# A change to a kernel

A Trainium2 kernel in raw Bass. Each change is traced through the code before it is run; then its result is given, and at the end why.

## The kernel

This version passes the check below. Parts that the changes do not touch are left out, as marked.

~~~python
import concourse.bass as bass
from concourse import mybir
from contextlib import ExitStack
FP32 = mybir.dt.float32
BF16 = mybir.dt.bfloat16
F16 = mybir.dt.float16
I32 = mybir.dt.int32
ALU = mybir.AluOpType
ACT = mybir.ActivationFunctionType
AX = mybir.AxisListType.X
RMAX = bass.bass_isa.ReduceOp.max
RADD = bass.bass_isa.ReduceOp.add
C = 96
KE = 4
H = 32
P = 128
TILE = 128
SUP = 4
ES = TILE * SUP
W = P - C
CH = 512
CT = CH // P
PARTS = 3
KR = PARTS * PARTS * KE
EPS = 1e-5
SPILL = 6
GT = 21
# ... lines 28 to 33 stand in the diff
        self.N, self.E = n, e
        self.NCH = -(-(n + W) // CH)
        self.NP = self.NCH * CH
        self.NT = self.NP // P
        self.SV = -(-e // ES)
        self.S = -(-self.SV // (2 * SPILL)) * 2 * SPILL
        self.EP = self.S * ES
# ... lines 41 to 48 stand in the diff
        self.sem, self.ahead = handle, ahead
    def start(self, engine):
        engine.sem_inc(self.sem, self.ahead)
    def at(self, item):
        return item + (1 + self.ahead)
class Turns:
# ... lines 55 to 57 left out
    def earlier(self, i, k, n):
        return i + (k - n) // self.unroll, (k - n) % self.unroll
    def absent(self, i, k):
        return isinstance(i, int) and not 0 <= self.unroll * i + k < self.count
    def run(self, engine, step, lag):
        for k in range(self.count + lag):
            step(k // self.unroll, k % self.unroll)
def gnn_kernel(nc, d, a, out):
    N, E, NP, NT, NCH, SV, S, EP, T = d.N, d.E, d.NP, d.NT, d.NCH, d.SV, d.S, d.EP, d.T
    NG, TD = d.NG, d.TD
    ctx = ExitStack()
    with ctx:
        ctx.enter_context(nc.allow_non_contiguous_dma(reason="short rows of node tables and parameters"))
        def sb(name, shape, dt=FP32):
            return ctx.enter_context(nc.sbuf_tensor(name, shape, dt))
        stage_sems = []
        def sem(name):
            stage_sems.append(nc.alloc_semaphore(name))
            return stage_sems[-1]
        def signal(name, ahead):
            return Signal(sem(name), ahead)
# ... lines 79 to 89 left out
        t_tab = dram("t_tab", (NP, H))
# ... lines 91 to 96 left out
        sT = sb("sT", [P, max(NP, (NT + 1) * (C + 1), 6 * S)])
        nf = sb("nf", [P, max(NP, T + NT * C)])
        src_i = sb("src_i", [P, T], I32)
        dstrel = sb("dstrel", [P, S, SUP])
        winid = sb("winid", [P, S])
        base_i = sb("base_i", [1, S], I32)
        ident = sb("ident", [P, P])
        iota_p = sb("iota_p", [P, P])
        iota_w = iota_p[:, 0:W]
# ... lines 106 to 113 left out
        zrow = sb("zrow", [1, C])
# ... lines 115 to 127 left out
        nstat = sb("nstat", [C, NCH, 6])
# ... lines 129 to 133 left out
        w1 = sb("w1", [C, 3, H])
        w2 = sb("w2", [H + 1, C])
        wc = sb("wc", [C + 1, H + 1])
        trep = sb("trep", [C, P])
        gbuf = sb("gbuf", [P, 4, SUP, C])
        idxb = sb("idxb", [P, 4, SUP], I32)
        lhs = sb("lhs", [P, 2, ES])
        rhs = sb("rhs", [P, 2, C])
        pre = sb("pre", [P, 2, SUP, C])
        msg = sb("msg", [P, 2, SUP, C + 1])
# ... lines 144 to 149 stand in the diff
        rk = x_flat[0:KR, 0:2 * ES].bitcast(BF16).rearrange("p (b s e) -> p b s e", b=2, e=ES)
        dstbc = x_flat[:, 0:2 * ES].bitcast(I32).rearrange("p (b e) -> p b e", e=ES)
        dst_i = nf[:, 0:T].bitcast(I32)
        sum_sq = nf[:, T:T + NT * C].rearrange("p (t c) -> p t c", c=C)
        nodes = Turns(NCH, 4, N // CH)
        NPC = 4 * nodes.loops
        AC = KE * EP // P // NPC
        araw = sT[:, 0:2 * AC].rearrange("p (b f) -> p b f", b=2)
        ares = sT[:, 2 * AC:6 * AC].rearrange("p (b f) -> p b f", b=4)
        parts = sT[:, 6 * AC:6 * AC + PARTS * 2 * AC].bitcast(BF16).rearrange("p (j b f) -> p j b f", j=PARTS, b=4)
# ... lines 160 to 191 left out
        dflat = dstrel[:, :, :].rearrange("p s t -> p (s t)")
# ... lines 193 to 202 left out
        with nc.Block() as block:
            @block.sync
            def _(sp):
                sp.dma_start(dst_i[:, :], a["dst"]).then_inc(l_dst, 16)
                sp.dma_start(we_f, a["W_edge"]).then_inc(l_we, 16)
                sp.dma_start(gbase_i[:, :], dst_tiles.rearrange("o (g e) -> o g e", e=GT * TILE)[:, :, 0]).then_inc(l_gb, 16)
                sp.dma_start(gt_i, dst_tiles.rearrange("o (g j e) -> j (o g) e", j=GT, e=TILE)[:, :, 0]).then_inc(l_gb, 16)
                for h in range(2):
                    sp.dma_start(x_all[:, h * NH:(h + 1) * NH, :], a["x"][:, h * NH:(h + 1) * NH, :]).then_inc(l_x[h], 16)
                sp.dma_start(src_i[:, :], a["src"]).then_inc(l_src, 16)
# ... lines 213 to 238 left out
            def _(g):
# ... lines 240 to 242 left out
                g.affine_select(out=ident[:, :], in_=ident[:, :], compare_op=ALU.not_equal, fill=1.0,
                                base=0, pattern=[[-1, P]], channel_multiplier=1).then_inc(c_pool, 1)
# ... lines 245 to 249 left out
                g.memset(zrow[:, :], 0.0).then_inc(c_pool, 1)
                g.memset(eps[:, :], EPS).then_inc(c_pool, 1)
                g.memset(msg[:, :, :, C:C + 1], 1.0).then_inc(c_pool, 1)
                g.memset(acc[:, 2:SUP, :], 0.0).then_inc(c_pool, 1)
# ... lines 254 to 259 left out
                g.memset(limits[:, 0:1], float(W - 1)).then_inc(c_pool, 1)
                g.memset(limits[:, 2:3], float(SLOT - 1)).then_inc(c_pool, 1)
                g.memset(limits[:, 4:5], float(P - 1)).then_inc(c_pool, 1)
                g.affine_select(out=rep_g, in_=rep_g, compare_op=ALU.is_ge, fill=0.0,
                                base=0, pattern=[[1, P]], channel_multiplier=-SLOT).then_inc(c_pool, 1)
                g.wait_ge(c_pool, 18)
                g.affine_select(out=rep_g, in_=rep_g, compare_op=ALU.is_ge, fill=0.0,
                                base=SLOT - 1, pattern=[[-1, P]], channel_multiplier=SLOT).then_inc(c_pool, 1)
                for h in range(2):
                    t = slice(h * NH, (h + 1) * NH)
                    g.wait_ge(mean_ok, h + 1)
                    g.tensor_tensor(x_all[:, t, :], x_all[:, t, :], mean[:, t].unsqueeze(2).to_broadcast([P, NH, C]),
                                    ALU.subtract).then_inc(centred, 1)
# ... lines 273 to 275 left out
            def _(pe):
# ... lines 277 to 286 left out
                pe.matmul(bank[0][:, 0:NG + 1], rep_g, gt_f, start=True, stop=True).then_inc(gb_mm, 1)
            @block.vector
            def _(dve):
# ... lines 290 to 314 left out
                dve.tensor_reduce(flag_f[:, 0:1], dflat, AX, ALU.max).then_inc(viol_ok, 1)
                dve.tensor_reduce(flag_f[:, 1:2], dflat, AX, ALU.min, negate=True).then_inc(viol_ok, 1)
                dve.wait_ge(l_gb, 32)
                dve.tensor_scalar(rep_g[0:1, :], rep_g[0:1, :], -1.0, None, ALU.add).then_inc(gb_ok, 1)
                dve.tensor_copy(gt_f[:, 0:NG], gt_i).then_inc(gb_ok, 1)
# ... lines 320 to 335 left out
                for h in range(2):
                    t = slice(h * NH, (h + 1) * NH)
                    dve.wait_ge(squared, h + 1)
                    dve.tensor_reduce(rstd[:, t], sum_sq[:, t, :], AX, ALU.add).then_inc(var_ok, 1)
# ... lines 340 to 387 left out
        def piece_part0(act, i, k):
# ... lines 389 to 393 left out
            act.activation(parts[:, 0, k, :], araw[:, k % 2, :], ACT.Copy).then_inc(split_0.sem, 1)
        def piece_rest1(g, i, k):
# ... lines 396 to 400 left out
            g.tensor_tensor(ares[:, k, :], araw[:, k % 2, :], parts[:, 0, k, :], ALU.subtract).then_inc(rest_1.sem, 1)
        def piece_part1(act, i, k):
# ... lines 403 to 405 left out
            act.activation(parts[:, 1, k, :], ares[:, k, :], ACT.Copy).then_inc(split_1.sem, 1)
        def piece_rest2(g, i, k):
# ... lines 408 to 411 left out
            g.tensor_tensor(ares[:, k, :], ares[:, k, :], parts[:, 1, k, :], ALU.subtract).then_inc(rest_2.sem, 1)
        def piece_part2(act, i, k):
# ... lines 414 to 416 left out
            act.activation(parts[:, 2, k, :], ares[:, k, :], ACT.Copy).then_inc(split_2.sem, 1)
        def piece_store(sp, i, k):
# ... lines 419 to 423 left out
            for j in range(PARTS):
                sp.dma_start(attr_out[j][c], parts[:, j, k, :]).then_inc(o_parts[k % 2], 16)
# ... lines 426 to 447 left out
        def node_copy(act, i, k):
# ... lines 449 to 453 left out
            act.activation(lhs[0:C, k % 2, :], bank[k % 2][0:C, :], ACT.Copy).then_inc(n_hT.sem, 1)
# ... lines 455 to 489 left out
        def node_stats(dve, i, k):
# ... lines 491 to 493 left out
            cols = min(CH, N - c * CH) if isinstance(i, int) else CH
            if cols > 0:
                dve.wait_ge(n_nf.sem, n_nf.at(c))
                dve.bn_stats(nstat[:, c, :], nf[0:C, bass.ds(c * CH, cols)]).then_inc(n_stat, 1)
# ... lines 498 to 511 left out
        with nc.Block() as block:
            @block.vector
            def _(dve):
                n_a.start(dve)
                n_b.start(dve)
                def step(i, k):
# ... lines 518 to 537 left out
            def _(g):
                rest_1.start(g)
                def step(i, k):
# ... lines 541 to 544 left out
            def _(pe):
                n_tr.start(pe)
                n_ab.start(pe)
                def step(i, k):
# ... lines 549 to 552 left out
            def _(act):
# ... lines 554 to 556 left out
                def step(i, k):
# ... lines 558 to 566 left out
            def _(sp):
                n_out.start(sp)
                o_split.start(sp)
                def step(i, k):
# ... lines 571 to 576 left out
                sp.dma_start(a_tab[N:N + 1, :], negrow[:, :]).then_inc(o_pad, 16)
# ... lines 578 to 600 left out
        with nc.Block() as block:
            def load_rows(sp, i, q):
# ... lines 603 to 605 left out
                for j in range(PARTS):
                    r = j * PARTS * KE
                    sp.dma_start(ek[r:r + PARTS * KE, b, :, :].rearrange("p s e -> p (s e)"),
                                 attr_rows[:, bass.ds((i * EG + q * HG) * ES, HG * ES)]).then_inc(e_land[b], 16)
            def spill_indices(act, i, j):
                n = NX * i + j
                act.wait_ge(x_out.sem, x_out.at(n - NX))
                act.activation(idxb[:, j, :], src_i[:, bass.ds(n * (SPILL * SUP) + (SPILL - 1) * SUP, SUP)],
                               ACT.Copy).then_inc(x_idx.sem, 1)
            def spill_gather(g, i, j):
# ... lines 616 to 619 left out
                for t in range(SUP):
                    g.indirect_dma_start(gbuf[:, j, t, :], None, a_tab[:, :],
                                         bass.IndirectOffsetOnAxis(ap=idxb[:, j, t:t + 1], axis=0)).then_inc(x_land[j], 16)
            def spill_store(sp, i, j):
                sp.wait_ge(x_land[j], i * (16 * SUP) + 16 * SUP)
# ... lines 625 to 696 left out
            def stats(dve, i, k, cols):
                if k % 2 == 0:
                    dve.wait_ge(e_relu.sem, e_relu.at(i * (EG // 2) + k // 2))
                dve.bn_stats(estat[:, i * EG + k, :],
                             er[:, (k // 2) % 3, (k % 2) * ES:(k % 2) * ES + cols]).then_inc(e_stat.sem, 1)
            @block.vector
            def _(dve):
# ... lines 704 to 709 left out
                dve.wait_ge(e_stat.sem, e_stat.at(SV - 1))
                dve.bn_aggr(agg2[:, 0:2], sT[0:C, 0:SV * 6]).then_inc(e_v, 1)
# ... lines 712 to 732 left out
        MT = 2 * SPILL
# ... lines 734 to 757 left out
        KW = HI * SLOT
        HB = KW // 2
        NE = d.NE
# ... lines 761 to 765 left out
        rel_e = x_flat[:, X1:X2].bitcast(BF16)[:, 0:NE * GT].rearrange("p (n j) -> p n j", j=GT)
# ... lines 767 to 776 left out
        NEB = (NE + 1) // 2
        dst_e = dflat[:, 0:TD].rearrange("p (g j) -> p g j", j=GT)
# ... lines 779 to 801 left out
        def copy_indices(act, i, k):
# ... lines 803 to 805 left out
            act.activation(idxb[:, k % 4, :], src_i[:, bass.ds((MT * i + k) * SUP, SUP)], ACT.Copy).then_inc(idx_ok.sem, 1)
        def gather(g, i, k):
# ... lines 808 to 812 left out
            for t in range(SUP):
                g.indirect_dma_start(gbuf[:, k % 4, t, :], None, a_tab[:, :],
                                     bass.IndirectOffsetOnAxis(ap=idxb[:, k % 4, t:t + 1], axis=0)).then_inc(g_land[k % 4], 16)
# ... lines 816 to 833 left out
        def load_targets(sp, i, k):
# ... lines 835 to 838 left out
            sp.dma_start(dstbc[C:P, k % 2, :],
                         a["dst_row"][:, bass.ds((MT * i + k) * ES, ES)].partition_broadcast(W)).then_inc(d_land[k % 2], 16)
        def load_window(sp, i, k):
            if msgs.absent(i, k):
                return
            base = sp.value_load(base_i[:, bass.ds(MT * i + k, 1)], min_val=0, max_val=N - 1)
            sp.wait_ge(w_ok.sem, w_ok.at(MT * i + k - 2))
            sp.sem_inc(turn, 1)
            sp.dma_start(wraw[C:P, k % 2, :], b_tab[bass.ds(base, W), :]).then_inc(w_land[k % 2], 16)
        def window_rows(dve, i, k):
# ... lines 849 to 852 left out
            dve.tensor_tensor(rhs[C:P, k % 2, :], wraw[C:P, k % 2, :], cstb[C:P, :], ALU.add).then_inc(w_ok.sem, 1)
# ... lines 854 to 866 left out
        def onehot_T(dve, i, k):
# ... lines 868 to 871 left out
            dve.tensor_scalar(lhs[C:P, k % 2, :], dstbc[C:P, k % 2, :], winid[C:P, bass.ds(MT * i + k, 1)],
                              None, ALU.is_equal).then_inc(ohT_ok.sem, 1)
        def onehot(dve, i, k):
# ... lines 875 to 877 left out
            dve.tensor_tensor(oh[:, k % 4, :, :], iota_w.unsqueeze(1).to_broadcast([P, SUP, W]),
                              dstrel[:, bass.ds(MT * i + k, 1), :].rearrange("p s t -> p (s t)").unsqueeze(2).to_broadcast([P, SUP, W]),
                              ALU.is_equal).then_inc(oh_ok.sem, 1)
# ... lines 881 to 891 left out
        def add_gathered(dve, i, k):
# ... lines 893 to 900 left out
            dve.tensor_tensor(pre[:, k % 2, :, :], ps_m(k), gbuf[:, k % 4, :, :], ALU.add).then_inc(m_pre.sem, 1)
# ... lines 902 to 908 left out
        def square(act, i, k):
# ... lines 910 to 913 left out
            act.activation(sq[:, k % 2, :, :], msg[:, k % 2, :, 0:C], ACT.Square).then_inc(m_sq.sem, 1)
        def accumulate(dve, i, k):
# ... lines 916 to 919 left out
            dve.tensor_tensor(acc[:, :, :], acc[:, :, :], sq[:, k % 2, :, :], ALU.add).then_inc(m_acc.sem, 1)
# ... lines 921 to 943 left out
        def add_window(dve, i, k):
            if msgs.absent(i, k):
                return
            base = dve.value_load(base_i[:, bass.ds(MT * i + k, 1)], min_val=0, max_val=N - 1)
            dve.wait_ge(f_mm.sem, f_mm.at(MT * i + k))
            dve.wait_ge(s_add.sem, s_add.at(MT * i + k - 1))
            cols = sT[0:C + 1, bass.ds(base, W)]
            dve.tensor_tensor(cols, cols, ps_f(k), ALU.add).then_inc(s_add.sem, 1)
# ... lines 952 to 969 left out
        def early_onehots(dve, k):
# ... lines 971 to 977 left out
            dve.tensor_scalar(low_e[:, n % 2, :], iota_le, lows[:, e % 2, j:j + 1], None, ALU.is_equal).then_inc(n_oh, 1)
# ... lines 979 to 989 left out
        def early_keep(act, k, b):
# ... lines 991 to 997 left out
            act.activation(stage[:, b * (HI // 2):(b + 1) * (HI // 2), j * SLOT:(j + 1) * SLOT],
                           bank[7][:, 0:HB].rearrange("p (h s) -> p h s", s=SLOT), ACT.Copy).then_inc(n_ok, 1)
        def early_store(act, k):
# ... lines 1001 to 1004 left out
            act.wait_ge(n_ok, 2 * GT * (e + 1))
# ... lines 1006 to 1020 left out
        def general_pass(tag, messages):
# ... lines 1022 to 1042 left out
            with nc.Block() as block:
                @block.sync
                def _(sp):
# ... lines 1046 to 1049 left out
                    with sp.Fori(0, SV * SUP) as t:
                        sp.dma_start(y_is, a["src"][:, bass.ds(t, 1)]).then_inc(y_load[0], 16)
                        sp.dma_start(y_id, a["dst"][:, bass.ds(t, 1)]).then_inc(y_load[1], 16)
                        sp.dma_start(y_drow, a["dst_row"][:, bass.ds(t * TILE, TILE)].partition_broadcast(P)).then_inc(y_load[2], 16)
                        if messages:
                            for j in range(PARTS):
                                r = j * PARTS * KE
                                sp.dma_start(rk[r:r + PARTS * KE, 0, 0, 0:TILE],
                                             attr_rows[:, bass.ds(t * TILE, TILE)]).then_inc(y_load[3 + j], 16)
                        sp.wait_ge(y_scat, t * 16 + 16)
                        sp.sem_inc(turn, 1)
                    with sp.Fori(0, NT) as t:
                        sp.dma_start(y_gs, s_tab[bass.ds(t * P, P), :]).then_inc(z_load, 16)
# ... lines 1063 to 1065 left out
                def _(g):
# ... lines 1067 to 1074 left out
                    with g.Fori(0, SV * SUP) as t:
                        wait_loads(g, t)
                        g.sem_inc(turn, 1)
                        def gather_rows(j, to, tab, idx):
                            g.indirect_dma_start(to, None, tab[:, :],
                                                 bass.IndirectOffsetOnAxis(ap=idx, axis=0)).then_inc(y_gath[j], 16)
# ... lines 1081 to 1086 left out
                        g.indirect_dma_start(s_tab[:, :], bass.IndirectOffsetOnAxis(ap=y_iw, axis=0), y_gs, None).then_inc(y_scat, 16)
                @block.vector
                def _(dve):
# ... lines 1090 to 1118 left out
                    if not messages:
                        with dve.Fori(0, NT) as t:
                            dve.wait_ge(z_tr, t + 1)
                            node_cols = sT[0:H, bass.ds(t * P, P)]
                            dve.tensor_tensor(node_cols, node_cols, bank[0][0:H, 0:P], ALU.add).then_inc(z_copy, 1)
# ... lines 1124 to 1139 left out
                def _(act):
                    if messages:
                        with act.Fori(0, SV * SUP) as t:
# ... lines 1143 to 1148 left out
                            act.activation(sq[:, 0, 0, :], y_msg[:, 0:C], ACT.Square).then_inc(y_act, 1)
                        with act.Fori(0, NT) as t:
                            act.wait_ge(z_tr, t + 1)
                            act.activation(sT[0:C + 1, bass.ds(t * P, P)], bank[0][0:C + 1, 0:P],
                                           ACT.Copy).then_inc(z_copy, 1)
        windowed = nc.values_load(flag_i[:, :], min_val=0, max_val=1)
        m0 = sem("m0")
        with nc.If(windowed):
            with nc.Block() as block:
                @block.gpsimd
                def _(g):
                    g.iota(iota_e, [[1, KW]], base=0, channel_multiplier=0,
                           allow_small_or_imprecise_dtypes=True).then_inc(n_iota, 1)
                    def step(i, k):
                        gather(g, i, k)
                    msgs.run(g, step, 0)
                @block.sync
                def _(sp):
                    def step(i, k):
# ... lines 1168 to 1171 left out
                    msgs.run(sp, step, 0)
                @block.tensor
                def _(pe):
                    for x in (r_mm, m_mm, s_mm, f_mm):
                        x.start(pe)
                    pe.wait_ge(sel_ok, 1)
# ... lines 1178 to 1184 stand in the diff
                        edge_product(pe, i, k)
                        early_counts(pe, MT * i + k - 1, 1)
                        message_product(pe, *msgs.earlier(i, k, 1))
                        sum_edges(pe, *msgs.earlier(i, k, 2))
                        early_counts(pe, MT * i + k, 0)
                        fold_blocks(pe, *msgs.earlier(i, k, 4))
                    msgs.run(pe, step, 4)
                @block.scalar
                def _(act):
                    for x in (r_ok, m_ok, m_sq, d_ok):
                        x.start(act)
                    def step(i, k):
                        copy_indices(act, i, k)
                        edge_relu(act, *msgs.earlier(i, k, 2))
                        early_keep(act, MT * i + k - 3, 1)
                        early_store(act, MT * i + k - 3)
                        message_relu(act, *msgs.earlier(i, k, 3))
                        early_keep(act, MT * i + k - 2, 0)
                        square(act, *msgs.earlier(i, k, 3))
                        keep_blocks(act, *msgs.earlier(i, k, 4))
                    msgs.run(act, step, 4)
                    act.wait_ge(o_adj, 32 * NE)
                @block.vector
                def _(dve):
                    dve.memset(sT[:, 0:NP], 0.0).then_inc(m0, 1)
                    dve.memset(acc[:, :, :], 0.0).then_inc(m0, 1)
                    dve.tensor_reduce(sel, ident[:, :].rearrange("p (t w) -> p w t", w=W), AX, ALU.add).then_inc(sel_ok, 1)
                    dve.wait_ge(m0, 2)
                    dve.wait_ge(n_iota, 1)
                    dve.tensor_copy(iota_ke, iota_e).then_inc(n_rel, 1)
                    dve.wait_ge(n_rel, 1)
                    dve.tensor_copy(iota_le, iota_p[:, :])
# ... lines 1217 to 1223 stand in the diff
                    early_keys(dve, 0)
                    early_onehots(dve, 0)
                    for x in (ohT_ok, w_ok, m_pre, m_acc, s_add):
                        x.start(dve)
                    def step(i, k):
# ... lines 1229 to 1231 left out
                        add_window(dve, *msgs.earlier(i, k, 5))
                        add_gathered(dve, *msgs.earlier(i, k, 1))
                        early_keys(dve, MT * i + k + 1)
                        early_onehots(dve, MT * i + k + 1)
                        accumulate(dve, *msgs.earlier(i, k, 2))
                    msgs.run(dve, step, 5)
# ... lines 1238 to 1243 left out
        u_cols = [g_flat[0:C + 1, 2 * CH:3 * CH], oh[0:C + 1, :, :, :].rearrange("p k t w -> p (k t w)")]
# ... lines 1245 to 1248 left out
        PADS = SV * ES - E
# ... lines 1250 to 1255 left out
        layer = Turns(NCH, 2)
# ... lines 1257 to 1260 left out
        p_deg = signal("p_deg", 2)
# ... lines 1262 to 1271 left out
        p_col = signal("p_col", 2)
        p_hid = signal("p_hid", 2)
        p_own = signal("p_own", 2)
        p_t = signal("p_t", 2)
        o_res = sem("o_res")
        o_zero = sem("o_zero")
        l_w5 = sem("l_w5")
# ... lines 1279 to 1287 stand in the diff
            return slice(c * CT, (c + 1) * CT)
# ... lines 1289 to 1295 stand in the diff
            return bank[6 + k][:, 0:CT * H].rearrange("p (t f) -> p t f", f=H)
        def layer_v1(act, i, k):
            if layer.absent(i, k):
                return
# ... lines 1300 to 1304 left out
        def layer_v(dve, i, k):
            if layer.absent(i, k):
# ... lines 1307 to 1310 left out
            dve.scalar_tensor_tensor(lhs[0:C + 1, k, :], sT[0:C + 1, chunk(c)], smc[:, :], v1_sb[:, k, :],
                                     ALU.mult, ALU.add).then_inc(p_v.sem, 1)
        def layer_product(pe, i, k):
            if layer.absent(i, k):
# ... lines 1315 to 1318 left out
            pe.wait_ge(p_deg.sem, p_deg.at(c - 2))
# ... lines 1320 to 1322 left out
        def layer_mean(dve, i, k):
            if layer.absent(i, k):
# ... lines 1325 to 1328 left out
            dve.tensor_tensor(xs, xs, ps_mixed(k)[:, :, 0:C], ALU.add).then_inc(p_x1.sem, 1)
            dve.wait_ge(p_x1.sem, p_x1.at(c))
            dve.tensor_reduce(mean[:, cols(c)], xs, AX, ALU.add).then_inc(p_mean, 1)
            dve.wait_ge(p_mean, c * 2 + 1)
            dve.tensor_scalar(mean[:, cols(c)], mean[:, cols(c)], 1.0 / C, None, ALU.mult).then_inc(p_mean, 1)
        def layer_degree(act, i, k):
# ... lines 1335 to 1338 left out
            act.activation(sdeg[:, cols(c)].unsqueeze(2), ps_mixed(k)[:, :, C:C + 1], ACT.Sqrt,
                           bias=ones[:, 0:1]).then_inc(p_deg.sem, 1)
        def layer_centre(g, i, k):
# ... lines 1342 to 1345 left out
            g.tensor_tensor(h2_all[:, cols(c), :], x_all[:, cols(c), :],
                            mean[:, cols(c)].unsqueeze(2).to_broadcast([P, CT, C]), ALU.subtract).then_inc(p_c.sem, 1)
        def layer_square(act, i, k):
# ... lines 1349 to 1353 left out
            act.activation(sq[:, k, :, :], h2_all[:, cols(c), :], ACT.Square).then_inc(p_sq.sem, 1)
        def layer_variance(dve, i, k):
# ... lines 1356 to 1359 left out
            dve.tensor_reduce(rstd[:, cols(c)], sq[:, k, :, :], AX, ALU.add).then_inc(p_var.sem, 1)
        def layer_std(act, i, k):
# ... lines 1362 to 1365 left out
            act.activation(rstd[:, cols(c)], rstd[:, cols(c)], ACT.Sqrt, bias=eps[:, :], scale=1.0 / C).then_inc(p_std.sem, 1)
        def layer_h2(dve, i, k):
# ... lines 1368 to 1370 left out
            dve.wait_ge(p_deg.sem, p_deg.at(c))
            dve.wait_ge(p_std.sem, p_std.at(c))
            dve.reciprocal(dinv[:, cols(c)], sdeg[:, cols(c)])
            dve.reciprocal(rstd[:, cols(c)], rstd[:, cols(c)]).then_inc(p_rec.sem, 1)
# ... lines 1375 to 1378 left out
        def layer_rows(g, i, k):
# ... lines 1380 to 1384 left out
            g.tensor_tensor(u_rows[:, k, :, 0:C], h2_all[:, cols(c), :],
                            dinv[:, cols(c)].unsqueeze(2).to_broadcast([P, CT, C]), ALU.mult)
            g.tensor_copy(u_rows[:, k, :, C:C + 1], sdeg[:, cols(c)].unsqueeze(2)).then_inc(p_u.sem, 1)
            g.tensor_tensor(x_all[:, cols(c), :], x_all[:, cols(c), :], h2_all[:, cols(c), :], ALU.add).then_inc(p_res.sem, 1)
        def layer_turn(pe, i, k):
            if layer.absent(i, k):
# ... lines 1391 to 1393 left out
            pe.wait_ge(p_col.sem, p_col.at(c - 2))
# ... lines 1395 to 1397 left out
        def layer_cols(act, i, k):
            if layer.absent(i, k):
# ... lines 1400 to 1402 left out
            act.wait_ge(p_hid.sem, p_hid.at(c - 2))
            act.activation(u_cols[k], bank[2 + k][0:C + 1, :], ACT.Copy).then_inc(p_col.sem, 1)
        def layer_hidden(pe, i, k):
            if layer.absent(i, k):
                return
            c = 2 * i + k
# ... lines 1409 to 1414 stand in the diff
            mine = tiles_of(c)
            pe.matmul(bank[6 + k][:, P:P + len(mine)], ones[0:1, :], dflat[0:1, mine.start:mine.stop],
                      start=True, stop=True).then_inc(p_hid.sem, 1)
        def layer_own(act, i, k):
            if layer.absent(i, k):
                return
# ... lines 1421 to 1431 stand in the diff
            hi, rest = hi_i[:, 0:len(mine)], t_rest[:, k, :, :]
# ... lines 1433 to 1442 stand in the diff
            dve.tensor_tensor(key_f[:, tiles], key_f[:, tiles], bank[6 + k][:, P:P + len(mine)], ALU.subtract).then_inc(q_t, 1)
            after(5)
            dve.tensor_tensor(parts[2], rest, parts[1], ALU.subtract).then_inc(q_t, 1)
            after(6)
            dve.scalar_tensor_tensor(key_f[:, tiles], hi, float(SLOT), key_f[:, tiles], ALU.mult, ALU.add).then_inc(q_t, 1)
            after(8)
            dve.tensor_copy(lo_f[:, tiles], src_i[:, tiles]).then_inc(p_t.sem, 1)
        def layer_store(sp, i, k):
            if layer.absent(i, k):
# ... lines 1452 to 1454 left out
            sp.dma_start(resid[:, cols(c), :], x_all[:, cols(c), :]).then_inc(o_res, 16)
        with nc.Block() as block:
            @block.sync
            def _(sp):
# ... lines 1459 to 1469 stand in the diff
                n = [0]
                def link(ins):
                    n[0] += 1
                    ins.then_inc(q_v, 1)
# ... lines 1474 to 1476 left out
                link(dve.tensor_reduce(col(TMP0), sT[0:C, 0:N], AX, ALU.add))
# ... lines 1478 to 1480 left out
                link(dve.scalar_tensor_tensor(col(TMP2), bank[7][0:C, 0:1], 1.0 / E, col(TMP1), ALU.mult, ALU.subtract))
# ... lines 1482 to 1488 left out
                dve.tensor_tensor(tm_l[:, C:C + 1], par[:, T_MSG:T_MSG + 1], col(TMP2), ALU.subtract).then_inc(q_lhs, 1)
# ... lines 1490 to 1492 left out
                last = sT[C:C + 1, N - 1:N]
                link(dve.tensor_scalar(last, last, -float(PADS), None, ALU.add))
# ... lines 1495 to 1499 left out
                def step(i, k):
                    layer_v(dve, i, k)
                    layer_mean(dve, *layer.earlier(i, k, 1))
                    layer_variance(dve, *layer.earlier(i, k, 2))
                    layer_h2(dve, *layer.earlier(i, k, 3))
                    layer_t(dve, *layer.earlier(i, k, 7))
                layer.run(dve, step, 7)
            @block.tensor
            def _(pe):
                for t in range(SUP):
                    ins = pe.matmul(bank[7][0:C, 0:1], acc[:, t, :], ones[:, 0:1], start=(t == 0), stop=(t == SUP - 1))
# ... lines 1511 to 1514 left out
                for j in range(3):
                    ins = pe.matmul(bank[5][0:C, 0:H], wgT[:, j, :], w1[:, j, :], start=(j == 0), stop=(j == 2))
                ins.then_inc(wc_mm, 1)
                for x in (p_mm, p_tr, p_hid):
                    x.start(pe)
                def step(i, k):
                    layer_product(pe, i, k)
                    layer_turn(pe, *layer.earlier(i, k, 4))
                    layer_hidden(pe, *layer.earlier(i, k, 6))
                layer.run(pe, step, 6)
            @block.scalar
            def _(act):
                act.wait_ge(q_row, 1)
                act.activation(aff[:, TMP3:TMP3 + 1], aff[:, TMP2:TMP2 + 1], ACT.Sqrt, bias=eps[0:C, :]).then_inc(q_std, 1)
# ... lines 1529 to 1535 stand in the diff
                    layer_square(act, *layer.earlier(i, k, 2))
                    layer_std(act, *layer.earlier(i, k, 3))
# ... lines 1538 to 1543 stand in the diff
                g.dma_start(wgT[:, :, :], a["W_gcn_T"].rearrange("(j p) c -> p j c", p=C)).then_inc(l_w5, 16)
                g.dma_start(w1[:, :, :], a["W1"].rearrange("(j p) h -> p j h", p=C)).then_inc(l_w5, 16)
                g.dma_start(w2[0:H, :], a["W2"]).then_inc(l_w5, 16)
                g.dma_start(w2[H:H + 1, :], a["b2"]).then_inc(l_w5, 16)
                g.dma_start(wc[C:C + 1, 0:H], a["b1"]).then_inc(l_w5, 16)
                g.wait_ge(l_w5, 16 * 5)
                def step(i, k):
                    layer_centre(g, i, k)
                    layer_rows(g, *layer.earlier(i, k, 2))
                layer.run(g, step, 2)
        end_stage()
        ND = d.ND
        AB = HI * P // 2
        N1 = NT * C // 2 + AB
        X6 = AB + 3 * HB
        X7 = X6 + 3 * P // 2
        X8 = X7 + HB
# ... lines 1561 to 1567 left out
        part = pre[:, :, 0, 0:H]
        o_slot = oh[:, 0:2, :, :].rearrange("p b t w -> p b (t w)")
# ... lines 1570 to 1579 left out
        a_ok = sem("a_ok")
        b_mm = sem("b_mm")
        b_sum = sem("b_sum")
        w_mm = sem("w_mm")
        w_add = sem("w_add")
        h_land = sem("h_land")
        h_mm = sem("h_mm")
        h_sum = sem("h_sum")
# ... lines 1588 to 1593 stand in the diff
            return psum[:, (n % 3) * 1024:(n % 3) * 1024 + 1024].rearrange("p (b f) -> p b f", b=2)[:, :, 0:HB]
        def edge_onehots(dve, n):
            col = d.late[n // GT] * GT + n % GT
            if n >= 3:
                dve.wait_ge(a_mm, n - 2)
            dve.tensor_scalar(o_key[:, n % 3, :], iota_k, key_f[:, col:col + 1], None, ALU.is_equal)
            dve.tensor_scalar(o_lo[:, n % 3, :], iota_l, lo_f[:, col:col + 1], None, ALU.is_equal).then_inc(e_oh, 1)
        def tile_counts(pe, n):
# ... lines 1602 to 1607 stand in the diff
            ins.then_inc(a_mm, 1)
        def keep_counts(act, n):
            w, j = n // GT, n % GT
            act.wait_ge(a_mm, n + 1)
            if j == 0 and w >= 2:
                act.wait_ge(b_mm, w - 1)
            act.activation(adj[w % 2][:, :, j * SLOT:(j + 1) * SLOT].rearrange("p (b h) s -> p b h s", b=2),
                           ps_a(n).rearrange("p b (h s) -> p b h s", s=SLOT), ACT.Copy).then_inc(a_ok, 1)
        def group_sums(pe, w, q):
            if q == 0:
                if w == 0:
                    pe.wait_ge(a_zero, 2)
                pe.wait_ge(a_ok, GT * (w + 1))
                if w >= 1:
                    pe.wait_ge(w_add, w)
            for h in share(HI, GT - BJ, q):
                ins = pe.matmul(bank[6][:, 0:C], adj[w % 2][:, h, :], t3[:, h, :], start=(h == 0), stop=(h == HI - 1))
            if q == GT - BJ - 1:
# ... lines 1626 to 1638 left out
        def early_sums(pe, e, q):
            if q == 0:
                if e == 0:
                    pe.wait_ge(h_zero, 4)
                pe.wait_ge(h_land, 64 * (e + 1))
                if e >= 1:
                    pe.wait_ge(hw_add, e)
            for h in share(HI, 2 * GT, q):
                ins = pe.matmul(bank[7][:, 0:C], early_block(h), t3[:, h, :], start=(h == 0), stop=(h == HI - 1))
            if q == 2 * GT - 1:
                ins.then_inc(h_mm, 1)
        def sums_of(early):
            return (bank[7], 1, h_mm, h_sum, hw_mm, hw_add, d.early) if early else (bank[6], 0, b_mm, b_sum, w_mm, w_add, d.late)
        def group_parts(dve, n, early):
            ps, k, mm, summed, placed, added, groups = sums_of(early)
            g = groups[n]
            dve.wait_ge(mm, n + 1)
            dve.tensor_reduce(part[:, k, :], ps[:, 0:C].rearrange("p (i c) -> p c i", i=PARTS), AX, ALU.add).then_inc(summed, 1)
            dve.tensor_scalar(o_slot[:, k, :], iota_p[:, :], grel[:, g:g + 1], None, ALU.is_equal).then_inc(summed, 1)
        def group_place(pe, n, early):
# ... lines 1659 to 1673 stand in the diff
            with nc.Block() as block:
                @block.sync
                def _(sp):
                    for e in range(NE):
                        early_load(sp, e)
                @block.gpsimd
                def _(g):
                    g.iota(iota_f, [[1, KW]], base=0, channel_multiplier=0,
                           allow_small_or_imprecise_dtypes=True).then_inc(k_iota, 1)
                    for n, home in homes:
                        g.memset(home[:, n * QS // 2:n * QS // 2 + 1], 0.0).then_inc(h_zero, 1)
# ... lines 1685 to 1704 stand in the diff
                        keep_counts(act, n)
                @block.vector
                def _(dve):
                    dve.wait_ge(k_iota, 1)
# ... lines 1709 to 1726 stand in the diff
            y_tab = sem("y_tab")
            with nc.Block() as block:
                @block.vector
                def _(dve):
                    dve.tensor_tensor(t_all, t3[:, :, 0:H], t3[:, :, H:2 * H], ALU.add).then_inc(y_sum, 1)
                    dve.wait_ge(y_sum, 1)
                    dve.tensor_tensor(t_all, t_all, t3[:, :, 2 * H:3 * H], ALU.add).then_inc(y_sum, 1)
                @block.sync
                def _(sp):
                    sp.wait_ge(y_sum, 2)
                    sp.dma_start(t_tab.rearrange("(t p) f -> p t f", p=P), t_all).then_inc(y_tab, 16)
# ... lines 1738 to 1740 left out
        z_sb = g_flat[0:H + 1, 0:2 * CH].rearrange("p (b n) -> p b n", b=2)
        o_sb = sq
        final = Turns(NCH, 2)
        RC = 5
        l_res = [sem(f"l_res{q}") for q in range(NCH // RC)]
# ... lines 1746 to 1750 left out
        def final_relu(act, i, k):
# ... lines 1752 to 1755 left out
            act.activation(z_sb[:, k, :], sT[0:H + 1, chunk(c)], ACT.Relu).then_inc(f_zr.sem, 1)
# ... lines 1757 to 1779 left out
        def final_store(sp, i, k):
# ... lines 1781 to 1784 left out
            sp.dma_start(out[:, cols(c), :], o_sb[:, k, :, :]).then_inc(o_out[k], 16)
# ... lines 1786 to 1790 left out
        with nc.Block() as block:
            @block.tensor
            def _(pe):
                f_o.start(pe)
                def step(i, k):
# ... lines 1796 to 1798 left out
            def _(act):
                f_zr.start(act)
                def step(i, k):
# ... lines 1802 to 1804 left out
            def _(dve):
                f_out.start(dve)
                def step(i, k):
# ... lines 1808 to 1810 left out
            def _(sp):
# ... lines 1812 to 1815 left out
                def step(i, k):
# ... lines 1817 to 1867 left out
~~~

## The check

Each version is built for the chip and then run in the instruction-level simulator with its race detector on. The run must end, and the outputs must be finite and agree with the reference within bounds. A version can fail by a data race, a semaphore race, a deadlock, NaN or inf, wrong values, a read of memory that it has not written, or a refusal by the build. The simulator fills memory that was never written with NaN and refuses most reads of bytes that still belong to an earlier tile. The race detector takes semaphore waits and drains, with what follows from them, as order. Queue order serves between TensorE's matmuls and transposes, except in the row-tile case below; on another engine it does not order a compute instruction's write after an earlier compute instruction's read, whatever the distance. It also counts as data races, when nothing orders them, two engines on one PSUM bank and 32-partition quadrant, reads included; two matmuls from different row tiles of one tiling mode into one bank and quadrant; and two Pool instructions in which different Q7 cores both read or both write the same 16 partitions, the cores being counted from each operand's start partition. A wait on an engine's compute instruction covers its earlier compute instructions. Most reads of SBUF or PSUM bytes last written under another tensor's name are refused, padding included.

## Change 1, to the kernel above

~~~diff
--- before.py
+++ after.py
@@ -28,6 +28,8 @@
 SLOT = 6
 QS = GT * SLOT
 EARLY = 26
+TAIL = 42
+TR = 4
 NEG = -1e30
 class Dims:
     def __init__(self, n, e):
@@ -41,8 +43,12 @@
         self.T = self.S * SUP
         self.NG = -(-self.SV * SUP // GT)
         self.TD = GT * self.NG
-        self.early = [g for g in range(4, self.NG, 5)][:self.SV // EARLY]
-        self.late = [g for g in range(self.NG) if g not in self.early]
+        self.counted = self.NG - TAIL
+        self.early = [g for g in range(3, self.counted, 4)][:self.SV // EARLY]
+        self.late = [g for g in range(self.counted) if g not in self.early]
+        self.first = self.counted * GT // SUP
+        assert self.counted * GT % SUP == 0
+        self.NTB = self.SV - self.first
         self.NE, self.ND = len(self.early), len(self.late)
 class Signal:
     def __init__(self, handle, ahead):
@@ -144,6 +150,7 @@
         sq = sb("sq", [P, 2, SUP, C])
         acc = sb("acc", [P, SUP, C])
         oh = sb("oh", [P, 4, SUP, W])
+        wide_rows = sb("wide_rows", [P, 2, SUP, H])
         psum = ctx.enter_context(nc.psum_tensor("psum", [P, 8 * 512], FP32))
         bank = [psum[:, i * 512:(i + 1) * 512] for i in range(8)]
         x_flat = x_all[:, :, :].rearrange("p t c -> p (t c)")
@@ -1178,7 +1185,7 @@
                     for b in range(2):
                         gs = d.early[b * NEB:(b + 1) * NEB]
                         ins = pe.matmul(bank[6 + b][:, 0:len(gs) * GT].rearrange("p (n j) -> p n j", j=GT), ones[0:1, :],
-                                        dst_e[0:1, gs[0]:gs[-1] + 1:5, :], start=True, stop=True)
+                                        dst_e[0:1, gs[0]:gs[-1] + 1:4, :], start=True, stop=True)
                     ins.then_inc(n_first, 1)
                     pe.wait_ge(n_rel, 2)
                     def step(i, k):
@@ -1217,7 +1224,7 @@
                     dve.wait_ge(n_first, 1)
                     for b in range(2):
                         gs = d.early[b * NEB:(b + 1) * NEB]
-                        ins = dve.tensor_tensor(rel_e[:, b * NEB:b * NEB + len(gs), :], dst_e[:, gs[0]:gs[-1] + 1:5, :],
+                        ins = dve.tensor_tensor(rel_e[:, b * NEB:b * NEB + len(gs), :], dst_e[:, gs[0]:gs[-1] + 1:4, :],
                                                 bank[6 + b][:, 0:len(gs) * GT].rearrange("p (n j) -> p n j", j=GT), ALU.subtract)
                     ins.then_inc(n_rel, 1)
                     dve.wait_ge(n_rel, 2)
@@ -1279,9 +1286,13 @@
         wc_mm = sem("wc_mm")
         t3 = nf[:, 0:NT * C // 2].bitcast(BF16).rearrange("p (t f) -> p t f", f=C)
         t_rest = pre[:, :, :, 0:H]
-        KP = -(-TD // NCH)
-        key_f = dflat[:, 0:TD]
-        lo_f = src_i[:, 0:TD].bitcast(FP32)
+        TK = GT * d.counted
+        KP = -(-TK // NCH)
+        key_f = dflat[:, 0:TK]
+        lo_f = src_i[:, 0:TK].bitcast(FP32)
+        t_row = wide_rows
+        p_row = signal("p_row", 2)
+        o_t = [sem("o_t0"), sem("o_t1")]
         hi_i = rhs[:, :, :].rearrange("p b c -> p (b c)")[:, 0:KP].bitcast(I32)
         q_t = sem("q_t")
         def cols(c):
@@ -1289,7 +1300,7 @@
         def chunk(c):
             return slice(c * CH, (c + 1) * CH)
         def tiles_of(c):
-            return range(c * KP, min((c + 1) * KP, TD))
+            return range(c * KP, min((c + 1) * KP, TK))
         def ps_mixed(k):
             return bank[k][:, 0:CT * (C + 1)].rearrange("p (t f) -> p t f", f=C + 1)
         def ps_t(k):
@@ -1409,6 +1420,7 @@
             pe.wait_ge(p_col.sem, p_col.at(c))
             pe.wait_ge(p_own.sem, p_own.at(c - 2))
             pe.wait_ge(p_t.sem, p_t.at(c - 2))
+            pe.wait_ge(p_row.sem, p_row.at(c - 2))
             pe.matmul(bank[4 + k][0:H + 1, :], wc[:, :], u_cols[k], start=True, stop=True)
             for t in range(CT):
                 pe.matmul(ps_t(k)[:, t, :], u_cols[k][0:C, t * P:(t + 1) * P], wc[0:C, 0:H], start=True, stop=True)
@@ -1421,11 +1433,26 @@
             c = 2 * i + k
             act.wait_ge(p_hid.sem, p_hid.at(c))
             act.activation(sT[0:H + 1, chunk(c)], bank[4 + k][0:H + 1, :], ACT.Copy).then_inc(p_own.sem, 1)
+        def layer_row(act, i, k):
+            if layer.absent(i, k):
+                return
+            c = 2 * i + k
+            act.wait_ge(p_hid.sem, p_hid.at(c))
+            act.wait_ge(p_t.sem, p_t.at(c - 2))
+            if c >= 2:
+                act.wait_ge(o_t[k], 16 * i)
+            act.activation(t_row[:, k, :, :], ps_t(k), ACT.Copy).then_inc(p_row.sem, 1)
+        def layer_row_store(sp, i, k):
+            if layer.absent(i, k):
+                return
+            c = 2 * i + k
+            sp.wait_ge(p_row.sem, p_row.at(c))
+            sp.dma_start(t_tab.rearrange("(t p) f -> p t f", p=P)[:, cols(c), :], t_row[:, k, :, :]).then_inc(o_t[k], 16)
         def layer_t(dve, i, k):
             if layer.absent(i, k):
                 return
             c = 2 * i + k
-            dve.wait_ge(p_hid.sem, p_hid.at(c))
+            dve.wait_ge(p_row.sem, p_row.at(c))
             dve.wait_ge(p_res.sem, p_res.at(c))
             mine = tiles_of(c)
             tiles = slice(mine.start, mine.stop)
@@ -1433,10 +1460,10 @@
             parts = [t3[:, cols(c), j * H:(j + 1) * H] for j in range(PARTS)]
             def after(n):
                 dve.wait_ge(q_t, 8 * c + n)
-            dve.tensor_copy(parts[0], ps_t(k)).then_inc(q_t, 1)
+            dve.tensor_copy(parts[0], t_row[:, k, :, :]).then_inc(q_t, 1)
             dve.tensor_scalar(hi, src_i[:, tiles], 7, None, ALU.logical_shift_right).then_inc(q_t, 1)
             after(1)
-            dve.tensor_tensor(rest, ps_t(k), parts[0], ALU.subtract).then_inc(q_t, 1)
+            dve.tensor_tensor(rest, t_row[:, k, :, :], parts[0], ALU.subtract).then_inc(q_t, 1)
             dve.tensor_scalar(src_i[:, tiles], src_i[:, tiles], P - 1, None, ALU.bitwise_and).then_inc(q_t, 1)
             after(3)
             dve.tensor_copy(parts[1], rest).then_inc(q_t, 1)
@@ -1459,11 +1486,15 @@
                 sp.dma_start(x_all[:, :, :], a["x"]).then_inc(l_x2, 16)
                 def step(i, k):
                     layer_store(sp, i, k)
-                layer.run(sp, step, 0)
+                    layer_row_store(sp, *layer.earlier(i, k, 4))
+                layer.run(sp, step, 4)
                 sp.wait_ge(p_t.sem, p_t.at(NCH - 1))
                 pad = N // P * (C // 2)
                 sp.dma_start(nf[N % P:N % P + 1, pad:pad + C // 2], zrow[:, 0:C // 2]).then_inc(o_zero, 16)
-                sp.wait_ge(o_zero, 16)
+                for k in range(2):
+                    sp.wait_ge(o_t[k], 16 * ((NCH + 1 - k) // 2))
+                sp.dma_start(t_tab[N:N + 1, :], zrow[:, 0:H]).then_inc(o_zero, 16)
+                sp.wait_ge(o_zero, 32)
                 sp.wait_ge(o_res, 16 * NCH)
             @block.vector
             def _(dve):
@@ -1529,7 +1560,7 @@
                 act.wait_ge(wc_mm, 1)
                 act.activation(wc[0:C, 0:H], bank[5][0:C, 0:H], ACT.Copy)
                 act.activation(wc[:, H:H + 1], ident[0:C + 1, C:C + 1], ACT.Copy)
-                for x in (p_deg, p_col, p_own):
+                for x in (p_deg, p_col, p_own, p_row):
                     x.start(act)
                 def step(i, k):
                     layer_v1(act, i, k)
@@ -1538,6 +1569,7 @@
                     layer_degree(act, *layer.earlier(i, k, 1))
                     layer_cols(act, *layer.earlier(i, k, 5))
                     layer_own(act, *layer.earlier(i, k, 7))
+                    layer_row(act, *layer.earlier(i, k, 7))
                 layer.run(act, step, 7)
             @block.gpsimd
             def _(g):
@@ -1588,6 +1620,57 @@
         hw_mm = sem("hw_mm")
         hw_add = sem("hw_add")
         BJ = 7
+        NTB = d.NTB
+        TSTEP = ND * GT // NTB
+        g_rows = sq[:, :, :, :].rearrange("p b t c -> p (b t c)")[:, 0:TR * SUP * H].rearrange("p (b t c) -> p b t c", b=TR, t=SUP)
+        o_tail = oh[:, 2:4, :, :]
+        t_land = [sem(f"t_land{k}") for k in range(TR)]
+        t_oh = sem("t_oh")
+        t_mm = sem("t_mm")
+        t_add = sem("t_add")
+        def tails_added(n):
+            return min(NTB, max(0, -(-(n - 3) // TSTEP)))
+        def late_added(n):
+            return min(ND, max(0, (n - 6) // GT - 1))
+        def early_added(n):
+            return min(NE, max(0, (n - 13) // (3 * GT)))
+        def ps_tail(b):
+            return bank[2 * (b * TSTEP % 3)][0:H, HB:HB + W]
+        def tail_gather(g, b):
+            if b >= TR:
+                g.wait_ge(t_mm, b - TR + 1)
+            first = (d.first + b) * SUP
+            for t in range(SUP):
+                g.indirect_dma_start(g_rows[:, b % TR, t, :], None, t_tab[:, :],
+                                     bass.IndirectOffsetOnAxis(ap=src_i[:, first + t:first + t + 1], axis=0)).then_inc(t_land[b % TR], 16)
+        def tail_onehot(dve, b):
+            if b >= 2:
+                dve.wait_ge(t_mm, b - 1)
+            dve.tensor_tensor(o_tail[:, b % 2, :, :], iota_w.unsqueeze(1).to_broadcast([P, SUP, W]),
+                              dstrel[:, d.first + b, :].unsqueeze(2).to_broadcast([P, SUP, W]),
+                              ALU.is_equal).then_inc(t_oh, 1)
+        def tail_product(pe, b):
+            n = b * TSTEP
+            pe.wait_ge(t_oh, b + 1)
+            pe.wait_ge(t_land[b % TR], 16 * SUP * (b // TR + 1))
+            if n >= 3:
+                pe.wait_ge(a_ok, n - 2)
+            for t in range(SUP):
+                ins = pe.matmul(ps_tail(b), g_rows[:, b % TR, t, :], o_tail[:, b % 2, t, :], start=(t == 0), stop=(t == SUP - 1))
+            ins.then_inc(t_mm, 1)
+        def tail_add(dve, b):
+            n = b * TSTEP + 3
+            base = dve.value_load(base_i[:, d.first + b:d.first + b + 1], min_val=0, max_val=N - 1)
+            dve.wait_ge(t_mm, b + 1)
+            dve.wait_ge(a_ok, b * TSTEP + 1)
+            if b >= 1:
+                dve.wait_ge(t_add, b)
+            if late_added(n):
+                dve.wait_ge(w_add, late_added(n))
+            if early_added(n):
+                dve.wait_ge(hw_add, early_added(n))
+            nodes_of = sT[0:H, bass.ds(base, W)]
+            dve.tensor_tensor(nodes_of, nodes_of, ps_tail(b), ALU.add).then_inc(t_add, 1)
         def share(n, steps, q):
             return range(n * q // steps, n * (q + 1) // steps)
         def ps_a(n):
@@ -1602,6 +1685,8 @@
             pe.wait_ge(e_oh, n + 1)
             if n >= 3:
                 pe.wait_ge(a_ok, n - 2)
+                if tails_added(n):
+                    pe.wait_ge(t_add, tails_added(n))
             for b in range(2):
                 ins = pe.matmul(ps_a(n)[:, b, :], o_lo[:, n % 3, :], o_key[:, n % 3, b * HB:(b + 1) * HB],
                                 start=True, stop=True)
@@ -1659,15 +1744,18 @@
             ps, k, mm, summed, placed, added, groups = sums_of(early)
             pe.wait_ge(summed, 2 * n + 2)
             pe.matmul(ps[0:H, P:2 * P], part[:, k, :], o_slot[:, k, :], start=True, stop=True).then_inc(placed, 1)
-        def group_add(dve, n, early, others):
+        def group_add(dve, n, early, at):
             ps, k, mm, summed, placed, added, groups = sums_of(early)
             g = groups[n]
             base = dve.value_load(gbase_i[:, g:g + 1], min_val=0, max_val=N - 1)
             dve.wait_ge(placed, n + 1)
             if n >= 1:
                 dve.wait_ge(added, n)
+            others = late_added(at) if early else early_added(at)
             if others >= 1:
                 dve.wait_ge(w_add if early else hw_add, others)
+            if tails_added(at):
+                dve.wait_ge(t_add, tails_added(at))
             nodes_of = sT[0:H, bass.ds(base, P)]
             dve.tensor_tensor(nodes_of, nodes_of, ps[0:H, P:2 * P], ALU.add).then_inc(added, 1)
         with nc.If(windowed):
@@ -1685,20 +1773,25 @@
                     g.memset(adj[0][:, :, QS:P], 0.0).then_inc(a_zero, 1)
                     g.wait_ge(k_v, 1)
                     g.memset(adj[1][:, :, QS:P], 0.0).then_inc(a_zero, 1)
+                    for b in range(NTB):
+                        tail_gather(g, b)
                 @block.tensor
                 def _(pe):
                     for w in range(ND + 2):
                         for j in range(GT):
                             if w < ND:
-                                tile_counts(pe, w * GT + j)
+                                n = w * GT + j
+                                if n % TSTEP == 0 and n // TSTEP < NTB:
+                                    tail_product(pe, n // TSTEP)
+                                tile_counts(pe, n)
                             if w >= 2 and j == 3:
                                 group_place(pe, w - 2, False)
                             if 1 <= w <= ND and j >= BJ:
                                 group_sums(pe, w - 1, j - BJ)
-                            if w % 4 >= 2 and w // 4 < NE:
-                                early_sums(pe, w // 4, (w % 4 - 2) * GT + j)
-                            if w % 4 == 0 and 1 <= w // 4 <= NE and j == 10:
-                                group_place(pe, w // 4 - 1, True)
+                            if w % 3 >= 1 and w // 3 < NE:
+                                early_sums(pe, w // 3, (w % 3 - 1) * GT + j)
+                            if w % 3 == 0 and 1 <= w // 3 <= NE and j == 10:
+                                group_place(pe, w // 3 - 1, True)
                 @block.scalar
                 def _(act):
                     for n in range(ND * GT):
@@ -1709,18 +1802,24 @@
                     dve.tensor_copy(iota_k, iota_f).then_inc(k_v, 1)
                     dve.tensor_copy(iota_l, iota_p[:, :]).then_inc(k_v, 1)
                     dve.wait_ge(k_v, 2)
+                    tail_onehot(dve, 0)
                     for w in range(ND + 2):
                         for j in range(GT):
+                            n = w * GT + j
                             if w < ND:
-                                edge_onehots(dve, w * GT + j)
+                                edge_onehots(dve, n)
+                            if (n + 5) % TSTEP == 0 and (n + 5) // TSTEP < NTB:
+                                tail_onehot(dve, (n + 5) // TSTEP)
                             if w >= 2 and j == 2:
                                 group_parts(dve, w - 2, False)
                             if w >= 2 and j == 6:
-                                group_add(dve, w - 2, False, min(max(0, (w - 1) // 4), NE))
-                            if w % 4 == 0 and 1 <= w // 4 <= NE and j == 9:
-                                group_parts(dve, w // 4 - 1, True)
-                            if w % 4 == 0 and 1 <= w // 4 <= NE and j == 13:
-                                group_add(dve, w // 4 - 1, True, w - 1)
+                                group_add(dve, w - 2, False, n)
+                            if w % 3 == 0 and 1 <= w // 3 <= NE and j == 9:
+                                group_parts(dve, w // 3 - 1, True)
+                            if w % 3 == 0 and 1 <= w // 3 <= NE and j == 13:
+                                group_add(dve, w // 3 - 1, True, n)
+                            if n >= 3 and (n - 3) % TSTEP == 0 and (n - 3) // TSTEP < NTB:
+                                tail_add(dve, (n - 3) // TSTEP)
         with nc.Else():
             t_all = x_flat[:, 0:NT * H].rearrange("p (t f) -> p t f", f=H)
             y_sum = sem("y_sum")
~~~

### Trace

**Step 1. Hunks in order.**
- Constants: `TAIL = 42`, `TR = 4`.
- `Dims`: `counted`, early groups every 4th from 3, `late`, `first`, `NTB`, plus an assert.
- New SBUF `wide_rows` `[P, 2, SUP, H]`, 1 KiB per partition.
- Two strides over `dst_e` become 4 (banks 6 and 7, `rel_e`).
- `TK`, `KP`, `key_f`, `lo_f`, `t_row`, `p_row`, `o_t`; `tiles_of` ends at `TK`.
- `layer_hidden` also waits `p_row`.
- `layer_row` (ACT, bank 6+k to `t_row`) and `layer_row_store` (SP, to `t_tab`) are new. `layer_t` reads `t_row`.
- SP loop gets lag 4, waits on `o_t`, and zeroes row N of `t_tab`. ACT starts `p_row` and calls `layer_row`.
- Tail helpers: `g_rows` in `sq`, `o_tail` in `oh[:, 2:4]`, `t_land`, `t_oh`, `t_mm`, `t_add`; `ps_tail` in columns HB:HB+W of an even bank among 0, 2, 4.
- `tile_counts` waits `t_add`; `group_add` takes a position `at`.
- Pool, PE and DVE loops call the tail functions; early work moves to a period of 3.

**Step 2. Sizes.** N and E are not printed. The old `early` list, the cap `SV // 26` and the piece layout fit E = 240000, N = 10000: NCH = 20, SV = 469, S = 480, NG = 90. These are assumed for the hand runs. Then counted = 48, and 48·21 = 1008 is divisible by 4, so the assert holds. `early` = 3, 7, ..., 47, so NE = 12 and ND = 36. `first` = 252, NTB = 217, TSTEP = 756 // 217 = 3. A strided slice from gs[0] by 4 yields six groups of 21, or 126 columns, inside one bank. `wide_rows` is small; a full space total cannot be formed.

**Step 3. `layer_row` and its store.** Is `t_row[:, k]` overwritten too soon? Chunk c waits for `p_t.at(c - 2)` (the DVE readers) and, from c = 2, `o_t[k] >= 16 * i`. At c = 2, i = 1, the value 16 means the only earlier DMA on that semaphore has landed; at c = 19, i = 9, the value is 144. No second store on `o_t[k]` is in flight then, because its source row is written after that wait. Bank 6+k: ACT reads after `p_hid`, and DVE reads columns P onward after `p_row`, so the two readers are ordered. PE rewrites the bank after `p_t` and `p_row` of c-2. These accesses are closed.

**Step 4. Row N and lag.** The last waits are 16·10 for each k (21 // 2 = 10 and 20 // 2 = 10). The zero row follows them, and `o_zero` 32 follows that. Could SP's lag of 4 form a cycle? `layer_row(c)` needs the store of c-2, issued after `layer_store(c+2)`. The printed DVE order has `layer_h2` for c+2 at step c+5, ahead of `layer_t(c)` at c+7, so the printed lines give no cycle. The wait lines of `layer_store` and `layer_rows` are partly left out.

**Step 5. Tail operands.** `src_i` from column 1008 is untouched by `layer_t`, since `tiles_of` stops at TK = 1008, so the gather indices stay integers. `g_rows[:, b % 4]` is reused after `t_mm >= b - 3`, and each `t_land` has one batch in flight. `o_tail[:, b % 2]` waits `t_mm >= b - 1`, which covers product b-2. `o_slot` uses `oh[:, 0:2]`, which is disjoint. The tail product has fp32 operands, K = 128, M = 32, 32 columns, and fits the bank at column HB if HB is near 240.

**Step 6. Adds into `sT`.** Three DVE adders write overlapping windows. At n = 21w + 6, `late_added` is w-1, and the late `group_add` precedes `tail_add` in the body, so that count includes it. At n = 63m + 13, `early_added` is m. `tails_added(n)` = ceil((n-3)/3) counts tails at earlier positions, which suits `group_add`, because the tail at the same n comes after it. These counts agree with DVE order.

**Step 7. Does the same count suit PE?** `ps_a(n)` uses banks 2·(n % 3) and the next one. `ps_tail(b)` is in the first bank used by tile n = b·TSTEP. Tile n + 3 writes that bank next. With b = 0, the tail is in bank 0, partitions 0-31.
- DVE at n = 3: `edge_onehots(3)` raises `e_oh` to 4, and only later does `tail_add(0)` read bank 0 after `t_mm >= 1` and `a_ok >= 1`.
- PE at n = 3: `tail_product(1)` comes first. It waits `t_oh >= 2`, `t_land[1] >= 64`, `a_ok >= 1`. `tail_onehot(1)` is issued when n + 5 = 3·1 would be n = -2.

**Step 8. Follow that last point.** (n + 5) % 3 == 0 first holds at n = 1, giving (1 + 5) // 3 = 2. So `tail_onehot(2)` is called at n = 1, and only `tail_onehot(0)` before the loop. `tail_onehot(1)` is never called with TSTEP = 3. The call for b = 2 makes `t_oh` 2, filling slot 0 with tail 2's targets, after a wait `t_mm >= 1`. Slot 1 is not filled by b = 1, so product 1 would read whatever `oh[:, 3]` holds. The total would be 216 increments against a last wait of 217. If TSTEP is 5 or more this gap does not arise; it depends on the assumed sizes.

**Step 9. Back to the bank.** `tile_counts(3)` waits `e_oh >= 4` and `a_ok >= 1`. `tails_added(3)` = 0, so no `t_add` wait is made. It writes bank 0, all partitions, columns 0:HB. Nothing orders it against `tail_add(0)`: `e_oh` 4 precedes that add on DVE, and `a_ok` is ACT's. In general tile b·TSTEP + 3 waits for `t_add >= b`, which covers tails 0 to b-1 and not tail b. So the off-by-one holds for every TSTEP. A middle trip, b = 100: tile 303 waits 100, while tail 100's add makes 101. The Trainium skill's PSUM page says two engines on one bank and quadrant collide even at disjoint columns. With TSTEP = 3, `tail_product(1)` also rewrites columns HB:HB+W of bank 0 before `tail_add(0)` is known to have read them.

**Step 10. Weighing.** The bank conflict between PE's tile b·TSTEP + 3 and DVE's `tail_add(b)` is unordered for any sizes, and is first met at tile 3. The missing one-hot of tail 1 leads to a stall only at the last product or to wrong values, later and dependent on sizes. The forecast is a data race on PSUM.

Verdict before the run: it fails with a data race (chance of passing: 4 in 100).

### Result

The version failed with a data race.

~~~text
PsumBankConflict: PSUM bank conflict (core 0): DVE READ(psum) and the earlier PE WRITE(psum) both use PSUM bank 0, partitions 0-31, and nothing orders them: the earlier instruction is PE instruction #8332 and engine DVE is only synchronized with PE instructions through #8327.
Prior Instruction I-103427 :  PE Matmult wait:S[a_ok]>=1 out=[dt.float32@psum_set:[[4096, 128], [1, 294]]] in=[dt.bfloat16@x_all_set+12544:[[19200, 128], [1, 294]], dt.bfloat16@x_all_set+14308:[[19200, 128], [1, 128]]] start_tensor_calc=True stop_tensor_calc=True tile_size=(128, 128) tile_position=(0, 0) 
Current Instruction I-128812 : DVE TensorTensor out=[dt.float32@sT_set:R[DVE_tmp_128815][[12800, 32], [1, 32]]] in=[dt.float32@sT_set:R[DVE_tmp_128815][[12800, 32], [1, 32]], dt.float32@psum_set+294:[[4096, 32], [1, 32]]] op=AluOpType.add  update:S[t_add]++1
~~~

## Trying a fix

Step 9 holds: `PE Matmult wait:S[a_ok]>=1` is tile 3, writing columns 0:294 of bank 0, while `tail_add(0)` reads `psum_set+294` there. PE must also await the tail read at position n. With TSTEP 3, the product must too; step 8's missing one-hot is mended alongside.

~~~diff
--- before.py
+++ after.py
@@ -1656,4 +1656,5 @@
             if n >= 3:
                 pe.wait_ge(a_ok, n - 2)
+                pe.wait_ge(t_add, tails_added(n + 1))
             for t in range(SUP):
                 ins = pe.matmul(ps_tail(b), g_rows[:, b % TR, t, :], o_tail[:, b % 2, t, :], start=(t == 0), stop=(t == SUP - 1))
@@ -1686,6 +1687,5 @@
             if n >= 3:
                 pe.wait_ge(a_ok, n - 2)
-                if tails_added(n):
-                    pe.wait_ge(t_add, tails_added(n))
+                pe.wait_ge(t_add, tails_added(n + 1))
             for b in range(2):
                 ins = pe.matmul(ps_a(n)[:, b, :], o_lo[:, n % 3, :], o_key[:, n % 3, b * HB:(b + 1) * HB],
@@ -1803,5 +1803,6 @@
                     dve.tensor_copy(iota_l, iota_p[:, :]).then_inc(k_v, 1)
                     dve.wait_ge(k_v, 2)
-                    tail_onehot(dve, 0)
+                    for b in range(4 // TSTEP + 1):
+                        tail_onehot(dve, b)
                     for w in range(ND + 2):
                         for j in range(GT):
~~~

At tile 3 the new count is 1, and tile b·TSTEP + 3 waits for b + 1 adds, so the read of tail b precedes the next write. The adds need only PE work from earlier positions, hence no cycle. With TSTEP of 5 or more the one-hot loop still issues only tail 0. The remaining risk is a second fault in the tail path or the early groups' new period, where some lines are left out. Chance of passing: 82 in 100.

The patched version passed the check.

The pass confirms the count with TSTEP at 4 or more; this version was not run on a chip. The second hunk, the wait in `tile_counts`, cures the fault and gives up no needed overlap. The product's wait repeats what tile n - 1 has awaited. "step 8's missing one-hot is mended" holds only if TSTEP is 4: at 5 or more nothing was missing and the loop changes nothing.

## Why change 1 failed

The rule is in the stated check and the Trainium skill's PSUM page: two engines on one bank and 32-partition quadrant with no order between them conflict, even at disjoint columns. Before the change, `keep_counts` was the only printed reader of these banks in this loop, and PE's `a_ok` wait covered it. The page records `PSUM_COLLISION` and wrong read data, so a chip would be harmed if the accesses overlap in time (not run).

The trace in hindsight. Step 9 decided it, for any `TSTEP`. Step 2's "N = 10000, NCH = 20" was assumed and is false: the message's rows of 19200 bf16 and 12800 fp32 give NT = 100, NP = 12800, NCH = 25. "TSTEP = 3" is false too, since it would put four tail matmuls between tiles 2 and 3, where the message's numbers leave room for none. `TSTEP` is thus at least 4. With `TAIL` = 42, `NTB` is at least 216, so `ND` is at least 42. Step 2's "E = 240000", with counted = 48 and ND = 36, and Step 5's TK = 1008 fall with it. So do Step 2's `first` = 252, NE = 12 and "six groups of 21, or 126 columns": an `ND` of at least 42 needs `counted` of at least 56, which gives `NE` of at least 14. Step 4's "16·10 for each k" should be 16·13 and 16·12, and Step 5's "near 240" should be 294. Step 8's gap rests on the false spacing: it would exist at 4 but not at 5 or more, and the runs do not tell these apart, because the patched version fills it either way. The trips with spacing 3 in Steps 7 and 9 fall too, as does the divisor 3 in Step 6's "ceil((n-3)/3)", which should be `TSTEP`. Step 4's doubt about a cycle is settled by the pass in the simulator.

To carry over. When a kernel puts a second result into spare columns of a rotating PSUM bank, check that the bank's next writer on another engine is ordered after that result's reader. Where a semaphore count gives that order, evaluate the count at the exact reuse index.
